# A change to a kernel

A Trainium2 kernel in raw Bass. Each change is traced through the code before it is run; then its result is given, and at the end why.

## The inputs

From the reference program:

~~~python
kernel_name = 'mk_audio_tower_d1_tok_audfeat1024_r4_c34dae'
~~~

The reference program's inputs, by name, type and shape:

~~~text
x: float32 [16, 750, 256]
L0_tok_conv_w: float32 [256, 256, 2]
L0_tok_conv_b: float32 [256]
L0_tok_fusion_ln_w: float32 [256]
L0_tok_fusion_ln_b: float32 [256]
L0_tok_final_ln_w: float32 [256]
L0_tok_final_ln_b: float32 [256]
L0_attn_Wqkv: float32 [256, 768]
L0_attn_bqkv: float32 [768]
L0_attn_Wproj: float32 [256, 256]
L0_attn_bproj: float32 [256]
L0_attn_w1: float32 [1, 32]
L0_attn_b1: float32 [32]
L0_attn_w2: float32 [32, 16]
L0_attn_b2: float32 [16]
L0_attn_c_param: float32 []
L0_attn_L_multiplier: float32 []
L0_ffn_Wq: float32 [16, 256, 16]
L0_ffn_Wk: float32 [16, 256, 16]
L0_ffn_Wv: float32 [16, 256, 16]
L0_ffn_gate_W: float32 [256, 8]
L0_ffn_W1: float32 [8, 256, 1024]
L0_ffn_b1: float32 [8, 1024]
L0_ffn_W2: float32 [8, 1024, 256]
L0_ffn_b2: float32 [8, 256]
L0_ffn_ln1_g: float32 [256]
L0_ffn_ln1_b: float32 [256]
L0_ffn_ln2_g: float32 [256]
L0_ffn_ln2_b: float32 [256]
~~~

## The kernel

This version passes the check below. Parts that the changes do not touch are left out, as marked.

~~~python
import concourse.bass as bass
from concourse import mybir
from concourse.alu_op_type import AluOpType as ALU
from contextlib import ExitStack
F32 = mybir.dt.float32
BF16 = mybir.dt.bfloat16
I32 = mybir.dt.int32
U32 = mybir.dt.uint32
ACT = mybir.ActivationFunctionType
AX_X = mybir.AxisListType.X
B, T_IN, C = 16, 750, 256
T = T_IN // 2
R = 125
NT = T // R
TILES = B * NT
KC = C // 128
H = 16
HD = C // H
W = 32
E = 8
FF = 4 * C
# ... lines 22 to 29 left out
def count(b, per, c):
    i, off, ways = b
    const = off * per + c
    return const if i is None else i * (ways * per) + const
def wait(eng, sem, value):
    if not isinstance(value, int) or value > 0:
        eng.wait_ge(sem, value)
def wait_alone(eng, *pairs):
    pairs = [(sem, value) for sem, value in pairs if not isinstance(value, int) or value > 0]
    if any(not isinstance(value, int) for _, value in pairs):
        pairs = [(sem, value if isinstance(value, int) else eng.to_reg(value)) for sem, value in pairs]
        eng.wait_ge(pairs[0][0], 1)
    for sem, value in pairs:
        eng.wait_ge(sem, value)
def skewed(eng, steps, prelude=None, ways=2):
    def body(b, lane):
        for k, step in steps:
            if b[0] is not None or 0 <= b[1] - k < B:
                step(before(b, k), (lane - k) % ways)
# ... lines 49 to 58 left out
def lane_count(b, per, c):
    i, off, ways = b
    const = off // ways * per + c
    return const if i is None else i * per + const
def before(b, n=1):
    return (b[0], b[1] - n, b[2])
def after(b):
    return before(b, -1)
def rows(b, j=0, n=1):
    at = count(b, NT, j)
    return slice(at, at + n) if isinstance(at, int) else bass.ds(at, n)
def row(b, j):
    at = count(b, NT, j)
    return at
class Memory:
    def __init__(self, nc, ctx, tag):
        self.nc, self.ctx, self.tag, self.sems = nc, ctx, tag, []
# ... lines 76 to 80 left out
    def sb(self, name, shape, dt=F32):
        return self.ctx.enter_context(self.nc.sbuf_tensor(f"{self.tag}_{name}", shape, dt))
    def ps(self, name, shape, dt=F32):
        return self.ctx.enter_context(self.nc.psum_tensor(f"{self.tag}_{name}", shape, dt))
    def sem(self, name):
        self.sems.append(self.nc.alloc_semaphore(f"{self.tag}_{name}"))
        return self.sems[-1]
def constants(nc, mem):
    ident = mem.sb("ident", [128, 128])
    neghalf = mem.sb("neghalf", [128, NT])
    eps = mem.sb("eps", [128, NT])
    set_done, sel_done = mem.sem("set_done"), mem.sem("sel_done")
    with nc.Block() as block:
        @block.gpsimd
        def _(pool):
            pool.memset(neghalf[:, :], -0.5)
            pool.memset(eps[:, :], LN_EPS)
            pool.memset(ident[:, :], 0.0).then_inc(set_done, 1)
            pool.wait_ge(set_done, 1)
            pool.affine_select(out=ident[:, :], in_=ident[:, :], compare_op=ALU.not_equal, fill=1.0,
                               base=0, pattern=[[-1, 128]], channel_multiplier=1).then_inc(sel_done, 1)
    return ident, neghalf, eps
def tokenize(nc, ident, neghalf, eps, hid, nd_dram, bias_dram, x, conv_w, conv_b, g_fuse, b_fuse, g_fin, b_fin,
# ... lines 104 to 109 left out
    with ExitStack() as ctx:
# ... lines 111 to 114 left out
        xin = m.sb("xin", [R, 2, NT, 2 * C])
# ... lines 116 to 135 left out
        x_in = [m.sem(f"x_in{n}") for n in range(2)]
        x_rows = x.rearrange("b t c -> (b t c)").rearrange("(g r c) -> r g c", r=R, c=2 * C)
# ... lines 138 to 157 left out
        block = ctx.enter_context(nc.Block())
        @block.sync
        def _(sp):
            def load(b, par):
                wait_alone(sp, (xt_full, count(b, NT, -NT)),
                               (skip_sum, count(b, 1, -1)))
                sp.dma_start(xin[:, par, :, :], x_rows[:, rows(b, 0, NT), :]).then_inc(x_in[par], 16)
            def chunk_load(c, par):
                wait_alone(sp, (hidden_done, count(c, 1, -1)))
                for g in range(G):
                    r0 = count(c, STEP, g * PR)
                    r_ = slice(r0, r0 + STEP) if isinstance(r0, int) else bass.ds(r0, STEP)
                    src = nd_dram[r_, :].rearrange("(a r) c -> a (r c)", a=1)
# ... lines 171 to 337 left out
        def _(pool):
# ... lines 339 to 341 left out
                def step(b, par):
                    wait_alone(pool, (aggr, count(b, NT, NT)))
                    pool.tensor_tensor(ve[:, par, :], mv[:, par, :, 1], eps[0:R, :], ALU.add).then_inc(eps_done, 1)
                    wait_alone(pool, (eps_done, count(b, 1, 1)))
                    pool.tensor_tensor(rs[:, par, :], ve[:, par, :], neghalf[0:R, :], ALU.pow).then_inc(rstd_done, 1)
# ... lines 347 to 358 left out
            for i in range(NT):
                pool.iota(rel[:, SEG[i]:SEG[i + 1]], [[-1, R * (i + 1)]], base=R * i, channel_multiplier=1,
                          allow_small_or_imprecise_dtypes=True)
                pool.iota(pos[:, i:i + 1], [[0, 1]], base=R * i, channel_multiplier=1,
                          allow_small_or_imprecise_dtypes=True)
# ... lines 364 to 369 left out
def attention(nc, ident, neghalf, eps, hid, first, wq_in, wk_in, wv_in, scale, bias, tail):
    tag = "a" if first else "f"
    with ExitStack() as ctx:
        m = Memory(nc, ctx, tag)
        XW = NT * R
        wqk = m.sb("wqk", [128, KC, 2 * C])
        wv = m.sb("wv", [128, KC, C])
# ... lines 377 to 409 left out
        p_o = m.ps("p_o", [128, 512])
        p_m = m.ps("p_m", [128, 512])
        S = {n: m.sem(n) for n in (
            "consts_in", "ones_set", "gaps_zeroed", "table_ready", "zeros_set", "mean_scaled", "shift_made", "no_bias", "wqk_ready", "bias_scaled", "stats", "aggr", "eps_added", "rstd", "normed", "xt_full", "xt_ready",
            "qk_full", "f_ready", "part0", "residual1", "part1", "part2", "v_full", "v_ready", "scored", "biased",
# ... lines 415 to 430 stand in the diff
        PAIRS = [range(j, min(j + 2, NT)) for j in range(0, NT, 2)]
        NP = len(PAIRS)
        block = ctx.enter_context(nc.Block())
        @block.sync
        def _(sp):
            for k in range(KC):
                for n, w_ in enumerate((wq_in, wk_in, wv_in)):
                    dst = wv[:, k, :] if n == 2 else w_stage[k][:, n * C:(n + 1) * C]
                    if not first:
                        dst = dst.rearrange("p (h d) -> p h d", d=HD)
# ... lines 441 to 444 left out
            def stacks(b, par):
                for blk in range(2 * KC):
# ... lines 447 to 449 left out
                    to, parts = (qs, Q_PARTS) if blk < KC else (ks, K_PARTS)
                    at = blk % KC * (H // KC)
# ... lines 452 to 465 stand in the diff
                    pb = before(b)
                    wait_alone(sp, (S2["summed"], count(pb, 1, 1)))
                    sp.dma_start(tail["y_rows"][:, rows(pb, 0, NT), :], y[:, 1 - par, :, :]).then_inc(y_out[1 - par], 16)
                    wait_alone(sp, (S2["resid_added"], count(pb, 1, 1)))
                    sp.dma_start(tail["h_rows"][:, rows(pb, 0, NT), :], hid[:, rows(pb, 0, NT), :]
                                 ).then_inc(h_out[1 - par], 16)
            run_batches(sp, lambda: stacks((None, 0, 2), 0), body)
            if not first:
                sp.wait_ge(S2["summed"], B)
                sp.dma_start(tail["y_rows"][:, (B - 1) * NT:B * NT, :], y[:, 1, :, :]).then_inc(y_out[1], 16)
                sp.wait_ge(S2["resid_added"], B)
                sp.dma_start(tail["h_rows"][:, (B - 1) * NT:B * NT, :],
                             hid[:, (B - 1) * NT:B * NT, :]).then_inc(h_out[1], 16)
# ... lines 479 to 485 stand in the diff
            def take_bank():
                if "by" in shared:
# ... lines 488 to 538 left out
            def weigh(b, par, h):
# ... lines 540 to 550 left out
                for s in range(NT):
                    at = (0, XW, 2 * XW - R)[s]
# ... lines 553 to 597 left out
            def body(b, par, prologue, epilogue):
# ... lines 599 to 635 left out
        def _(dve):
# ... lines 637 to 680 left out
            def normalize(b, par, g):
# ... lines 682 to 692 left out
                dst = y[:, par, :, g * 4 * HD:(g + 1) * 4 * HD].rearrange("p j (q d) -> p j q d", q=4)
# ... lines 694 to 716 left out
                dve.tensor_copy(tail["logits"][:, rows(b, 0, NT), :],
                                p_m[0:R, 0:NT * E].rearrange("p (j e) -> p j e", e=E)).then_inc(S["out_added"], 1)
# ... lines 719 to 725 left out
            def body(b, par, prologue, epilogue):
                nxt, last = after(b), before(b)
# ... lines 728 to 778 left out
        def _(act):
# ... lines 780 to 829 left out
            def body(b, par, prologue, epilogue):
                for n in range(H):
                    if epilogue:
                        for step, arg in epi.get(n, []):
                            step(before(b), 1 - par, arg)
                    for step, arg in own.get(n, []):
                        step(b, par, arg)
                    if prologue:
                        for step, arg in pro.get(n, []):
                            step(after(b), 1 - par, arg)
                    if n == 14 and (b[0] is not None or b[1] < B - 2):
                        norm_scale(before(b, -2), par, 0)
                    exponentiate(b, par, n)
                    probs_back(b, par, n - 1)
# ... lines 844 to 858 left out
        def _(pool):
# ... lines 860 to 881 left out
            def output_bias(b, par, _):
                wait_alone(pool, (S["out_added"], count(b, NP, NP)))
                hb = hid[:, rows(b, 0, NT), :]
                pool.tensor_tensor(hb, hb, over_tiles(ob), ALU.add).then_inc(S["tail_done"], 1)
            def root_y(b, par, _):
                wait_alone(pool, (S2["aggr_y"], count(b, NT, NT)))
                pool.tensor_tensor(y_ve[:, :], y_mv[:, :, 1], eps[0:R, :], ALU.add).then_inc(S2["eps_y"], 1)
                wait_alone(pool, (S2["eps_y"], count(b, 1, 1)),
                                 (S2["normed_y"], count(b, NT, 0)))
                pool.tensor_tensor(y_rs[:, :], y_ve[:, :], neghalf[0:R, :], ALU.pow).then_inc(S2["rstd_y"], 1)
            def shift(b, par, _):
# ... lines 893 to 903 stand in the diff
                pool.tensor_tensor(yb, yb, over_tiles(ob), ALU.mult).then_inc(S2["gained"], 1)
                wait_alone(pool, (S2["gained"], count(b, 1, 1)))
                pool.tensor_tensor(yb, yb, xr[:, par, :, :], ALU.add).then_inc(S2["summed"], 1)
            def add_residual(b, par, _):
                wait_alone(pool, (S2["summed"], count(b, 1, 1)))
                hb = hid[:, rows(b, 0, NT), :]
                pool.tensor_tensor(hb, hb, y[:, par, :, :], ALU.add).then_inc(S2["resid_added"], 1)
# ... lines 911 to 915 left out
            def body(b, par, prologue, epilogue):
                ahead = b[0] is not None or b[1] < B - 2
                for n in range(H):
                    if prologue:
                        for step, arg in pro.get(n, []):
                            step(after(b), 1 - par, arg)
                    if epilogue:
                        for step, arg in epi.get(n, []):
# ... lines 924 to 942 stand in the diff
                pool.wait_ge(S["consts_in"], 16 * N_CONST)
                pool.wait_ge(S["zeros_set"], 1)
# ... lines 945 to 960 left out
        for par in range(2):
# ... lines 962 to 968 left out
def attend_with(nc, ident, neghalf, eps, hid, bias, bias_dram, wqkv, bqkv, wproj, bproj):
# ... lines 970 to 973 left out
    def mask_table(pool, table_in, table_ready):
        for q in range(4):
            pool.wait_ge(table_in[q], 16)
            for i in range(NT):
                diag = bias[:, q * 4:(q + 1) * 4, SEG[i] + R * i:SEG[i + 1]]
                pool.affine_select(out=diag, in_=diag, compare_op=ALU.is_ge, fill=NEG, base=0,
                                   pattern=[[0, 4], [-1, R]], channel_multiplier=1).then_inc(table_ready, 1)
    def load(sp, qkb, vb, ob, ob2, wo, wg, consts_in):
        for n in range(2 * KC):
            sp.dma_start(qkb[:, n:n + 1], bqkv[n * 128:(n + 1) * 128].rearrange("(h d a) -> d h a", d=HD, a=1),
                         allow_slow_non_contiguous=True).then_inc(consts_in, 16)
        for vec, sb in ((bqkv[2 * C:3 * C], vb), (bproj, ob)):
            sp.dma_start(sb[:, :], vec.rearrange("(a c) -> a c", a=1).to_broadcast([R, C])).then_inc(consts_in, 16)
        sp.dma_start(wo[:, :, :], wproj.rearrange("(k p) n -> p k n", p=128)).then_inc(consts_in, 16)
    cols = [lambda k, n=n: wqkv[k * 128:(k + 1) * 128, n * C:(n + 1) * C] for n in range(3)]
# ... lines 989 to 995 stand in the diff
        zeroed, masked = m.sem("zeroed"), m.sem("masked")
        with nc.Block() as block:
            @block.gpsimd
            def _(pool):
                pool.memset(mask[:, :], 0.0).then_inc(zeroed, 1)
                pool.wait_ge(zeroed, 1)
                for i in range(NT):
                    diag = mask[:, SEG[i] + R * i:SEG[i + 1]]
                    pool.affine_select(out=diag, in_=diag, compare_op=ALU.is_ge, fill=NEG, base=0,
                                       pattern=[[-1, R]], channel_multiplier=1).then_inc(masked, 1)
        def load(sp, qkb, vb, ob, ob2, wo, wg, consts_in):
            for vec, sb in ((g1, ob), (b1, ob2)):
                sp.dma_start(sb[:, :], vec.rearrange("(a c) -> a c", a=1).to_broadcast([R, C])).then_inc(consts_in, 16)
            sp.dma_start(wg[:, :, :], gate_w.rearrange("(k p) n -> p k n", p=128)).then_inc(consts_in, 16)
        cols = [lambda k, w=w: w[:, k * 128:(k + 1) * 128, :].rearrange("h p d -> p h d") for w in (wq, wk, wv)]
        attention(nc, ident, neghalf, eps, hid, False, *cols, float(C) ** -0.5,
# ... lines 1012 to 1027 stand in the diff
        NC_ = -(-N_TOK // SLOT)
        eid = m.sb("eid", [R, TILES, E])
        upper = m.sb("upper", [R, 128])
        ones = m.sb("ones", [R, 128])
        top = m.sb("top", [R, 2, TILES])
        lg2 = m.sb("lg2", [R, TILES, E])
        eq = m.sb("eq", [R, TILES, E])
# ... lines 1035 to 1041 left out
        onesg = m.sb("onesg", [128, TILES])
        steps = m.sb("steps", [128, E, NC_])
        over = m.sb("over", [128, E, NC_])
        ntile = m.sb("ntile", [128, E])
        tend = m.sb("tend", [128, E])
# ... lines 1047 to 1079 stand in the diff
                      allow_small_or_imprecise_dtypes=True).then_inc(pool_set, 1)
            pool.memset(upper[:, :], 1.0).then_inc(pool_set, 1)
            pool.memset(ones[:, :], 1.0).then_inc(pool_set, 1)
            pool.memset(onesg[:, :], 1.0).then_inc(pool_set, 1)
            pool.iota(steps[:, :, :], [[0, E], [SLOT, NC_]], base=0, channel_multiplier=0,
# ... lines 1085 to 1130 stand in the diff
            def step(ins):
# ... lines 1132 to 1149 stand in the diff
            step(dve.tensor_scalar(esum[:, :], ediff[:, :], 1.0, None, ALU.add))
            step(dve.reciprocal(weights[:, 0, :], esum[:, :]))
            step(dve.tensor_tensor(weights[:, 1, :], ediff[:, :], weights[:, 0, :], ALU.mult))
            dve.wait_ge(ranked, 1)
            step(dve.tensor_copy(total[:, :, :], p_total[:, :].rearrange("p (g e) -> p g e", e=E)))
# ... lines 1155 to 1164 left out
            step(dve.tensor_tensor(slot[:, :, :], p_rank[0:R, :].rearrange("p (g e) -> p g e", e=E),
                                   incl[0:R, :, :], ALU.add))
            step(dve.tensor_tensor(slot[:, :, :], slot[:, :, :], base[0:R, :].rearrange("p (a e) -> p a e", a=1)
                                   .to_broadcast([R, TILES, E]), ALU.add))
# ... lines 1169 to 1201 stand in the diff
        res = m.sb("res", [SLOT, 2, C])
        p_x = m.ps("p_x", [128, 512])
# ... lines 1204 to 1228 stand in the diff
                wait(pe, x_in[par], lane_count(t, 16, 16))
                wait(pe, xt_ready, count(t, 1, 0))
                for k in range(KC):
                    mm = pe.transpose(p_x[:, k * 128:(k + 1) * 128], xin[:, par, k * 128:(k + 1) * 128], ident[:, :])
                mm.then_inc(xt_full, 1)
            def layer1(t, par):
                e = expert(pe, t)
                wait(pe, xt_ready, count(t, 1, 1))
# ... lines 1237 to 1250 left out
            def layer2(t, par):
                e = expert(pe, t)
                wait(pe, y_ready, count(t, 1, -1))
                for f in range(FT):
                    if f == 0:
                        wait(pe, ht0_ready, count(t, 1, 1))
                    if f == FT // 2:
                        wait(pe, ht1_ready, count(t, 1, 1))
# ... lines 1259 to 1267 stand in the diff
                transpose_h(t, par)
            pe.wait_ge(weights_in, n_weights)
            transpose_x((None, 0, 2), 0)
            slot_tiles(pe, body)
# ... lines 1272 to 1278 stand in the diff
                    act.activation(hT[:, par, n * FT // 2:(n + 1) * FT // 2, :].rearrange("p f s -> p (f s)"),
                                   p_t[n][:, :], ACT.Relu).then_inc(done, 1)
# ... lines 1281 to 1290 stand in the diff
                dve.tensor_copy(xT[:, par, :, :].rearrange("p k s -> p (k s)"), p_x[:, 0:C]).then_inc(xt_ready, 1)
            def add_b1(t, par):
                e = expert(dve, t)
                for n in range(2):
                    wait(dve, h_full, count(t, 2, n + 1))
                    wait(dve, ht_full, count(t, 2, -2))
                    dve.tensor_tensor(hid[:, par, n * HALF:(n + 1) * HALF], p_h[n][:, :],
                                      b1[:, bass.ds(e * FF + n * HALF, HALF)], ALU.add).then_inc(h_ready, 1)
            def result(t, par):
                e = expert(dve, t)
                wait(dve, y_full, count(t, 1, 1))
# ... lines 1302 to 1329 stand in the diff
    with ExitStack() as ctx:
        m = Memory(nc, ctx, "comb")
        gain, shift = m.sb("gain", [R, C]), m.sb("shift", [R, C])
        WAYS = 4
# ... lines 1334 to 1338 left out
        consts_in, weighted, mixed, stats, aggr, eps_added, rstd, normed, gained, shifted, summed = (
            m.sem(n) for n in ("consts_in", "weighted", "mixed", "stats", "aggr", "eps_added", "rstd", "normed",
                               "gained", "shifted", "summed"))
        x_in = [m.sem(f"x_in{n}") for n in range(WAYS)]
        out_done = [m.sem(f"out_done{n}") for n in range(WAYS)]
        e_rows = moe_dram[0:2 * N_TOK, :].rearrange("(c g r) d -> r c g d", c=2, r=R)
        h_rows = h_dram.rearrange("(g r) c -> r g c", r=R)
        o_rows = out.rearrange("b t c -> (b t) c").rearrange("(g r) c -> r g c", r=R)
        block = ctx.enter_context(nc.Block())
        @block.sync
        def _(sp):
            for vec, sb in ((g2, gain), (b2, shift)):
                sp.dma_start(sb[:, :], vec.rearrange("(a c) -> a c", a=1).to_broadcast([R, C])).then_inc(consts_in, 16)
            def load(b, lane):
                wait_alone(sp, (summed, count(b, 1, 1 - WAYS)))
                for c in range(2):
                    sp.dma_start(eo[:, lane, c, :, :], e_rows[:, c, rows(b, 0, NT), :]).then_inc(x_in[lane], 16)
                sp.dma_start(hy[:, lane, :, :], h_rows[:, rows(b, 0, NT), :]).then_inc(x_in[lane], 16)
            skewed(sp, [(0, load)], ways=WAYS)
        @block.scalar
        def _(act):
            def store(b, lane):
                wait(act, summed, count(b, 1, 1))
                act.dma_start(o_rows[:, rows(b, 0, NT), :], acc[:, lane, :, :]).then_inc(out_done[lane], 16)
            skewed(act, [(0, store)], ways=WAYS)
            for n in range(WAYS):
                act.wait_ge(out_done[n], 16 * B // WAYS)
# ... lines 1366 to 1395 left out
        def _(pool):
            def over_tiles(v):
                return v[:, :].rearrange("p (a c) -> p a c", a=1).to_broadcast([R, NT, C])
            def root(b, lane):
                wait_alone(pool, (aggr, count(b, NT, NT)))
                pool.tensor_tensor(ve[:, lane, :], mv[:, lane, :, 1], eps[0:R, :], ALU.add).then_inc(eps_added, 1)
                wait_alone(pool, (eps_added, count(b, 1, 1)))
                pool.tensor_tensor(rs[:, lane, :], ve[:, lane, :], neghalf[0:R, :], ALU.pow).then_inc(rstd, 1)
            def affine(b, lane):
                ab = acc[:, lane, :, :]
                wait_alone(pool, (normed, count(b, NT, NT)))
                pool.tensor_tensor(ab, ab, over_tiles(gain), ALU.mult).then_inc(gained, 1)
                wait_alone(pool, (gained, count(b, 1, 1)))
# ... lines 1409 to 1419 stand in the diff
        w2s = m.sb("w2s", [128, E * FT * C])
        b1s = m.sb("b1s", [SLOT, E * FF])
        b2s = m.sb("b2s", [SLOT, E * C])
        weights_in, biases_in = m.sem("weights_in"), m.sem("biases_in")
        def load_weights(queue, experts_):
            for e in experts_:
                queue.dma_start(w1s[:, :, e * FF:(e + 1) * FF], w1[e].rearrange("(k p) f -> p k f", p=128)
                             ).then_inc(weights_in, 16)
                queue.dma_start(w2s[:, e * FT * C:(e + 1) * FT * C].rearrange("p (f c) -> p f c", c=C),
                             w2[e].rearrange("(f p) c -> p f c", p=128)).then_inc(weights_in, 16)
        def load_biases(queue):
# ... lines 1431 to 1438 stand in the diff
    def dram(name, shape):
        return nc.dram_tensor(name, shape, F32, kind="Internal").ap()
    nd_dram = dram("nd_scratch", (128, CAUSAL))
# ... lines 1442 to 1448 stand in the diff
        logits = m.sb("logits", [R, TILES, E])
        ident, neghalf, eps = constants(nc, m)
        with ExitStack() as held:
            hid = Memory(nc, held, "held").sb("hid", [R, TILES, C])
# ... lines 1453 to 1460 stand in the diff
        "L0_attn_b1", "L0_attn_w2", "L0_attn_b2", "L0_attn_c_param", "L0_attn_L_multiplier", "L0_ffn_Wq", "L0_ffn_Wk",
        "L0_ffn_Wv", "L0_ffn_gate_W", "L0_ffn_W1", "L0_ffn_b1", "L0_ffn_W2", "L0_ffn_b2", "L0_ffn_ln1_g",
# ... lines 1463 to 1480 left out
~~~

## The check

Each version is built for the chip and then run in the instruction-level simulator with its race detector on. The run must end, and the outputs must be finite and agree with the reference within bounds. A version can fail by a data race, a semaphore race, a deadlock, NaN or inf, wrong values, a read of memory that it has not written, or a refusal by the build. The simulator fills memory that was never written with NaN and refuses most reads of bytes that still belong to an earlier tile.

## Change 1, to the kernel above

~~~diff
--- before.py
+++ after.py
@@ -415,16 +415,12 @@
             "exped", "pt_full", "ptx_ready", "pty_ready", "weighed", "o_evac", "o_back", "recip", "y_ready",
             "yt_full", "yt_ready", "out_full", "out_added", "tail_done")}
         S2 = {} if first else {n: m.sem(n) for n in ("stats_y", "aggr_y", "eps_y", "rstd_y", "normed_y", "gained",
-                                                     "shifted", "summed", "resid_added", "ids_set",
-                                                     "empty_set")}
+                                                     "shifted", "summed", "resid_added")}
         stacked = [m.sem(f"stacked{n}") for n in range(2)]
         table_in = [m.sem(f"table_in{n}") for n in range(4)] if first else None
         y_out = [m.sem(f"y_out{n}") for n in range(2)]
         h_out = [m.sem(f"h_out{n}") for n in range(2)]
         if not first:
-            empty = m.sb("empty", [SLOT, 2, CLEAR, ROWW])
-            id_step = m.sb("id_step", [SLOT, CLEAR], I32)
-            cleared = [m.sem(f"cleared{n}") for n in range(2)]
             y_st, y_mv = m.sb("y_st", [R, NT, 6]), m.sb("y_mv", [R, NT, 2])
             y_ve, y_rs = m.sb("y_ve", [R, NT]), m.sb("y_rs", [R, NT])
         N_CONST = tail["n_const"]
@@ -452,14 +448,7 @@
                     for r, c in enumerate(parts):
                         sp.dma_start(to[par][r * HD:(r + 1) * HD, at:at + H // KC, :],
                                      part[c][:, blk, :]).then_inc(stacked[n], 16)
-            def clear(b, par):
-                wait_alone(sp, (S2["ids_set"], count(b, 1, 1)))
-                at = count(b, CLEAR, 0)
-                at = slice(at, at + CLEAR) if isinstance(at, int) else bass.ds(at, CLEAR)
-                sp.dma_start(tail["slot_rows"][:, at, :], empty[:, par, :, :]).then_inc(cleared[par], 16)
             def body(b, par, prologue, epilogue):
-                if not first:
-                    clear(b, par)
                 if prologue:
                     stacks(after(b), 1 - par)
                 if epilogue and not first:
@@ -479,7 +468,6 @@
                 for n in range(2):
                     sp.wait_ge(y_out[n], 16 * B // 2)
                     sp.wait_ge(h_out[n], 16 * B // 2)
-                    sp.wait_ge(cleared[n], 16 * B // 2)
         @block.tensor
         def _(pe):
             shared = {}
@@ -893,11 +881,6 @@
                 wait_alone(pool, (S["normed"], count(b, NT, NT)),
                                  (S2["summed"], count(b, 1, -1)))
                 pool.tensor_tensor(xr[:, par, :, :], xn[:, :, :], over_tiles(ob2), ALU.add).then_inc(S2["shifted"], 1)
-            def number(b, par):
-                ids = empty[:, par, :, C].bitcast(I32)
-                wait_alone(pool, (S2["ids_set"], count(b, 1, 2)),
-                                 (cleared[par], lane_count(b, 16, 16)))
-                pool.tensor_tensor(ids, ids, id_step[:, :], ALU.add).then_inc(S2["ids_set"], 1)
             def gain(b, par, _):
                 yb = y[:, par, :, :]
                 wait_alone(pool, (S2["normed_y"], count(b, NT, NT)))
@@ -924,19 +907,10 @@
                             step(before(b), 1 - par, arg)
                     if ahead and n == 12:
                         root(before(b, -2), par, 0)
-                if not first and ahead:
-                    number(b, par)
             def start():
                 if not first:
                     pool.memset(qkb[:, :], 0.0).then_inc(S["no_bias"], 1)
                     pool.memset(vb[:, :], 0.0).then_inc(S["no_bias"], 1)
-                    pool.memset(empty[:, :, :, 0:C], 0.0).then_inc(S2["empty_set"], 1)
-                    pool.iota(id_step[:, :], [[0, CLEAR]], base=2 * CLEAR * SLOT, channel_multiplier=0
-                              ).then_inc(S2["empty_set"], 1)
-                    pool.wait_ge(S2["empty_set"], 2)
-                    for n in range(2):
-                        pool.iota(empty[:, n, :, C].bitcast(I32), [[SLOT, CLEAR]], base=DUMP + n * CLEAR * SLOT,
-                                  channel_multiplier=1).then_inc(S2["ids_set"], 1)
                 for n in range(2):
                     pool.memset(vx[n][:, :, :, HD:VW], 1.0).then_inc(S["ones_set"], 1)
                 pool.memset(zeros[:, :], 0.0).then_inc(S["zeros_set"], 1)
@@ -989,7 +963,7 @@
     attention(nc, ident, neghalf, eps, hid, True, *cols, float(HD) ** -0.5,
               lambda h, i: bias[:, h, SEG[i]:SEG[i + 1]],
               {"load": load, "n_const": 5 * KC + 3, "load_table": load_table, "mask_table": mask_table})
-def attend_in_ffn(nc, ident, neghalf, eps, hid, logits, y_dram, h_dram, slots_dram, wq, wk, wv, gate_w, g1, b1):
+def attend_in_ffn(nc, ident, neghalf, eps, hid, logits, y_dram, h_dram, wq, wk, wv, gate_w, g1, b1):
     with ExitStack() as ctx:
         m = Memory(nc, ctx, "mask")
         mask = m.sb("mask", [R, CAUSAL])
@@ -1012,16 +986,13 @@
                   lambda h, i: mask[:, SEG[i]:SEG[i + 1]],
                   {"load": load, "n_const": 3 * KC + 3, "logits": logits,
                    "y_rows": y_dram.rearrange("(g r) c -> r g c", r=R),
-                   "h_rows": h_dram.rearrange("(g r) c -> r g c", r=R),
-                   "slot_rows": slots_dram.rearrange("(t p) c -> p t c", p=SLOT)})
+                   "h_rows": h_dram.rearrange("(g r) c -> r g c", r=R)})
 N_TOK = B * T
 SLOT = 128
 SLOT_TILES = (2 * N_TOK + E * (SLOT - 1)) // SLOT
-ROWW = C + 1
 DUMP = 2 * N_TOK
 N_RES = DUMP + SLOT_TILES * SLOT
-CLEAR = -(-SLOT_TILES // B)
-def route(nc, logits, weights, expert_of, y_dram, slots_dram, load_weights, load_biases):
+def route(nc, logits, weights, expert_of, src, dst, load_weights, load_biases):
     with ExitStack() as ctx:
         m = Memory(nc, ctx, "route")
         GE = TILES * E
@@ -1047,33 +1018,30 @@
         base = m.sb("base", [128, E])
         slot, picked = lg2, eq
         slotf = m.sb("slotf", [R, 2, TILES])
-        sloti = m.sb("sloti", [R, 2, TILES], U32)
-        dest = m.sb("dest", [R, 2, TILES], I32)
+        tile_of = m.sb("tile_of", [R, 2, TILES])
+        row_of = m.sb("row_of", [R, 2, TILES])
+        pair_id = m.sb("pair_id", [R, 2, TILES])
+        row_no = m.sb("row_no", [R, SLOT])
+        tile_no = m.sb("tile_no", [R, SLOT_TILES])
+        unused = m.sb("unused", [SLOT, SLOT_TILES])
+        found = m.sb("found", [SLOT, SLOT_TILES])
+        other = m.sb("other", [SLOT, SLOT_TILES])
+        source = m.sb("source", [SLOT, SLOT_TILES])
+        NB = 8
+        in_row = m.sb("in_row", [R, NB, SLOT])
+        in_tile = m.sb("in_tile", [R, NB, SLOT_TILES])
         tid = m.sb("tid", [1, SLOT_TILES, E])
         past = tid
         texp = m.sb("texp", [1, SLOT_TILES])
-        NB = 6
-        EARLY, EVERY = 3, 7
-        ybuf = [[m.sb(f"ybuf{c}{n}", [R, ROWW]) for n in range(NB)] for c in range(2)]
+        EARLY = 3
         p_rank = m.ps("p_rank", [128, GE])
         p_total = m.ps("p_total", [128, GE])
-        dve_step, pool_set, chosen, ranked, exp_done, slots_ready, dest_set = (m.sem(n) for n in (
-            "dve_step", "pool_set", "chosen", "ranked", "exp_done", "slots_ready", "dest_set"))
-        y_copied = m.sem("y_copied")
-        y_in = [m.sem(f"y_in{n}") for n in range(NB)]
-        sent = [[m.sem(f"sent{c}{n}") for n in range(NB)] for c in range(2)]
-        y_rows = y_dram.rearrange("(g r) c -> g r c", r=R)
+        p_ids = m.ps("p_ids", [SLOT, 512])
+        dve_step, pool_set, chosen, ranked, exp_done, placed, added = (m.sem(n) for n in (
+            "dve_step", "pool_set", "chosen", "ranked", "exp_done", "placed", "added"))
         block = ctx.enter_context(nc.Block())
         def over_experts(v):
             return v.rearrange("p (g a) -> p g a", a=1).to_broadcast([v.shape[0], v.shape[1], E])
-        @block.sync
-        def _(sp):
-            for g in range(TILES):
-                n = g % NB
-                if g >= NB:
-                    sp.wait_ge(sent[0][n], 16 * (g // NB))
-                    sp.wait_ge(y_copied, g - NB + 1)
-                sp.dma_start(ybuf[0][n][:, 0:C], y_rows[g]).then_inc(y_in[n], 16)
         @block.gpsimd
         def _(pool):
             pool.iota(eid[:, :, :], [[0, TILES], [1, E]], base=-E, channel_multiplier=0,
@@ -1085,46 +1053,37 @@
                       allow_small_or_imprecise_dtypes=True).then_inc(pool_set, 1)
             pool.iota(tid[:, :, :], [[1, SLOT_TILES], [0, E]], base=0, channel_multiplier=0,
                       allow_small_or_imprecise_dtypes=True).then_inc(pool_set, 1)
-            pool.iota(dest[:, :, :], [[N_TOK, 2], [R, TILES]], base=0, channel_multiplier=1).then_inc(pool_set, 1)
-            pool.wait_ge(pool_set, 7)
+            pool.iota(pair_id[:, :, :], [[N_TOK, 2], [R, TILES]], base=1, channel_multiplier=1,
+                      allow_small_or_imprecise_dtypes=True).then_inc(pool_set, 1)
+            pool.iota(row_no[:, :], [[1, SLOT]], base=0, channel_multiplier=0,
+                      allow_small_or_imprecise_dtypes=True).then_inc(pool_set, 1)
+            pool.iota(tile_no[:, :], [[1, SLOT_TILES]], base=0, channel_multiplier=0,
+                      allow_small_or_imprecise_dtypes=True).then_inc(pool_set, 1)
+            pool.iota(unused[:, :], [[SLOT, SLOT_TILES]], base=DUMP + 1, channel_multiplier=1,
+                      allow_small_or_imprecise_dtypes=True).then_inc(pool_set, 1)
+            pool.wait_ge(pool_set, 10)
             pool.affine_select(out=upper[:, :], in_=upper[:, :], compare_op=ALU.is_gt, fill=0.0, base=0,
                                pattern=[[1, 128]], channel_multiplier=-1).then_inc(pool_set, 1)
-            pool.wait_ge(slots_ready, 1)
-            for g in range(TILES):
-                n = g % NB
-                for c in range(2):
-                    pool.wait_ge(dest_set, 2 * g + c + 1)
-                    if c == 0:
-                        pool.wait_ge(y_in[n], 16 * (g // NB + 1))
-                    else:
-                        pool.wait_ge(y_copied, g + 1)
-                    pool.indirect_dma_start(out=slots_dram, out_offset=bass.IndirectOffsetOnAxis(
-                        ap=sloti[:, c, g:g + 1], axis=0), in_=ybuf[c][n][:, :], in_offset=None).then_inc(sent[c][n], 16)
-            for n in range(NB):
-                for c in range(2):
-                    pool.wait_ge(sent[c][n], 16 * (TILES // NB))
         @block.scalar
         def _(act):
             load_weights(act, range(EARLY))
             act.wait_ge(chosen, 2)
             act.activation(ediff[:, :], ediff[:, :], ACT.Exp).then_inc(exp_done, 1)
-            for g in range(TILES):
-                n = g % NB
-                act.wait_ge(y_in[n], 16 * (g // NB + 1))
-                if g >= NB:
-                    act.wait_ge(sent[1][n], 16 * (g // NB))
-                act.activation(ybuf[1][n][:, 0:C], ybuf[0][n][:, 0:C], ACT.Copy).then_inc(y_copied, 1)
-                if g % EVERY == EVERY - 1 and g // EVERY < E - EARLY:
-                    load_weights(act, [EARLY + g // EVERY])
-                if g == EVERY * (E - EARLY):
-                    load_biases(act)
+            load_weights(act, range(EARLY, E))
+            load_biases(act)
         @block.tensor
         def _(pe):
             pe.wait_ge(chosen, 1)
-            pe.wait_ge(pool_set, 8)
+            pe.wait_ge(pool_set, 11)
             b2 = both[:, :, :].rearrange("p g e -> p (g e)")
             pe.matmul(p_rank[:, :], upper[:, :], b2, start=True, stop=True)
             pe.matmul(p_total[:, :], ones[:, :], b2, start=True, stop=True).then_inc(ranked, 1)
+            for g in range(TILES):
+                for c in range(2):
+                    u = 2 * g + c
+                    pe.wait_ge(placed, 2 * u + 2)
+                    pe.matmul(p_ids[:, 0:SLOT_TILES], in_row[:, u % NB, :], in_tile[:, u % NB, :],
+                              start=(u == 0), stop=(u == 2 * TILES - 1)).then_inc(added, 1)
         @block.vector
         def _(dve):
             n_steps = [0]
@@ -1132,18 +1091,18 @@
                 ins.then_inc(dve_step, 1)
                 n_steps[0] += 1
                 dve.wait_ge(dve_step, n_steps[0])
-            dve.wait_ge(pool_set, 8)
-            src = logits[:, :, :]
+            dve.wait_ge(pool_set, 11)
+            left = logits[:, :, :]
             for c in range(2):
-                step(dve.tensor_reduce(top[:, c, :], src, axis=AX_X, op=ALU.max))
-                step(dve.tensor_tensor(eq[:, :, :], src, over_experts(top[:, c, :]), ALU.is_equal))
+                step(dve.tensor_reduce(top[:, c, :], left, axis=AX_X, op=ALU.max))
+                step(dve.tensor_tensor(eq[:, :, :], left, over_experts(top[:, c, :]), ALU.is_equal))
                 step(dve.tensor_tensor(eq[:, :, :], eq[:, :, :], eid[:, :, :], ALU.mult))
                 step(dve.tensor_reduce(idx[:, c, :], eq[:, :, :], axis=AX_X, op=ALU.min))
                 step(dve.tensor_tensor(hot[:, c, :, :], eid[:, :, :], over_experts(idx[:, c, :]), ALU.is_equal))
                 if c == 0:
                     step(dve.scalar_tensor_tensor(out=lg2[:, :, :], in0=hot[:, 0, :, :], scalar=-BIG,
-                                                  in1=src, op0=ALU.mult, op1=ALU.add))
-                    src = lg2[:, :, :]
+                                                  in1=left, op0=ALU.mult, op1=ALU.add))
+                    left = lg2[:, :, :]
             dve.tensor_tensor(both[:, :, :], hot[:, 0, :, :], hot[:, 1, :, :], ALU.add).then_inc(chosen, 1)
             dve.tensor_tensor(ediff[:, :], top[:, 1, :], top[:, 0, :], ALU.subtract).then_inc(chosen, 1)
             dve.wait_ge(exp_done, 1)
@@ -1169,33 +1128,51 @@
             for c in range(2):
                 step(dve.tensor_tensor(picked[:, :, :], hot[:, c, :, :], slot[:, :, :], ALU.mult))
                 step(dve.tensor_reduce(slotf[:, c, :], picked[:, :, :], axis=AX_X, op=ALU.add))
-            dve.tensor_copy(sloti[:, :, :], slotf[:, :, :]).then_inc(slots_ready, 1)
+            step(dve.tensor_scalar(tile_of[:, :, :], slotf[:, :, :], 1.0 / SLOT, (0.5 - SLOT / 2) / SLOT,
+                                   ALU.mult, ALU.add))
+            step(dve.tensor_scalar(tile_of[:, :, :], tile_of[:, :, :], float(2 ** 23), None, ALU.add))
+            step(dve.tensor_scalar(tile_of[:, :, :], tile_of[:, :, :], float(-2 ** 23), None, ALU.add))
+            step(dve.scalar_tensor_tensor(out=row_of[:, :, :], in0=tile_of[:, :, :], scalar=float(-SLOT),
+                                          in1=slotf[:, :, :], op0=ALU.mult, op1=ALU.add))
+            for g in range(TILES):
+                for c in range(2):
+                    u = 2 * g + c
+                    if u >= NB:
+                        dve.wait_ge(added, u - NB + 1)
+                    dve.tensor_scalar(in_row[:, u % NB, :], row_no[:, :], row_of[:, c, g:g + 1], None,
+                                      ALU.is_equal).then_inc(placed, 1)
+                    dve.tensor_scalar(in_tile[:, u % NB, :], tile_no[:, :], tile_of[:, c, g:g + 1],
+                                      pair_id[:, c, g:g + 1], ALU.is_equal, ALU.mult).then_inc(placed, 1)
             step(dve.tensor_tensor(past[:, :, :], tid[:, :, :], tend[0:1, :].rearrange("p (a e) -> p a e", a=1)
                                    .to_broadcast([1, SLOT_TILES, E]), ALU.is_ge))
             step(dve.tensor_reduce(texp[:, :], past[:, :, :], axis=AX_X, op=ALU.add))
             step(dve.tensor_scalar(expert_of[:, :], texp[:, :], float(E - 1), None, ALU.min))
-            for g in range(TILES):
-                n = g % NB
-                for c in range(2):
-                    if g >= NB:
-                        dve.wait_ge(sent[c][n], 16 * (g // NB))
-                    dve.tensor_copy(ybuf[c][n][:, C:ROWW].bitcast(I32), dest[:, c, g:g + 1]).then_inc(dest_set, 1)
+            dve.wait_ge(added, 2 * TILES)
+            step(dve.tensor_copy(found[:, :], p_ids[:, 0:SLOT_TILES]))
+            step(dve.scalar_tensor_tensor(out=other[:, :], in0=found[:, :], scalar=0.0, in1=unused[:, :],
+                                          op0=ALU.is_equal, op1=ALU.mult))
+            step(dve.tensor_tensor(other[:, :], other[:, :], found[:, :], ALU.add))
+            step(dve.tensor_scalar(dst[:, :], other[:, :], -1.0, None, ALU.add))
+            step(dve.tensor_scalar(source[:, :], found[:, :], N_TOK + 0.5, float(-N_TOK), ALU.is_gt, ALU.mult))
+            step(dve.tensor_tensor(source[:, :], source[:, :], found[:, :], ALU.add))
+            step(dve.tensor_scalar(src[:, :], source[:, :], -1.0, 0.0, ALU.add, ALU.max))
 def slot_tiles(eng, body):
-    first, last = 2, 1 + (SLOT_TILES - 3) % 2
+    first, last = 2, 3 + (SLOT_TILES - 5) % 2
     for n in range(first):
-        body((None, n, 2), n % 2, False)
+        body((None, n, 2), n % 2, SLOT_TILES - 1 - n)
     with eng.Fori(0, (SLOT_TILES - first - last) // 2) as i:
         for par in range(2):
-            body((i, first + par, 2), par, False)
+            body((i, first + par, 2), par, last + 1 - par)
     for n in range(SLOT_TILES - last, SLOT_TILES):
-        body((None, n, 2), n % 2, n == SLOT_TILES - 1)
-def experts(nc, ident, w1, w2, b1, b2, expert_of, slots_dram, out_dram, weights_in, n_weights, biases_in, n_biases):
+        body((None, n, 2), n % 2, SLOT_TILES - 1 - n)
+def experts(nc, ident, w1, w2, b1, b2, expert_of, src, dst, y_dram, out_dram, weights_in, n_weights, biases_in, n_biases):
     FT = FF // 128
     HALF = FF // 2
     with ExitStack() as ctx:
         m = Memory(nc, ctx, "moe")
-        xin = m.sb("xin", [SLOT, 2, ROWW])
-        ids = m.sb("ids", [SLOT, 2], I32)
+        xin = m.sb("xin", [SLOT, 2, C])
+        takes = m.sb("takes", [SLOT, 2], U32)
+        goes = m.sb("goes", [SLOT, 2], U32)
         xT = m.sb("xT", [128, 2, KC, SLOT])
         hid = m.sb("hid", [SLOT, 2, FF])
         hT = m.sb("hT", [128, 2, FT, SLOT])
@@ -1204,25 +1181,17 @@
         p_h = [m.ps(f"p_h{n}", [128, 512]) for n in range(2)]
         p_t = [m.ps(f"p_t{n}", [128, 512]) for n in range(2)]
         p_y = [m.ps(f"p_y{n}", [128, 512]) for n in range(2)]
-        xt_full, xt_ready, h_full, h_ready, ht_full, ht0_ready, ht1_ready, y_full, y_ready, ids_ready = (
+        xt_full, xt_ready, h_full, h_ready, ht_full, ht0_ready, ht1_ready, y_full, y_ready, takes_ready, goes_ready = (
             m.sem(n) for n in ("xt_full", "xt_ready", "h_full", "h_ready", "ht_full", "ht0_ready", "ht1_ready",
-                               "y_full", "y_ready", "ids_ready"))
+                               "y_full", "y_ready", "takes_ready", "goes_ready"))
         x_in = [m.sem(f"x_in{n}") for n in range(2)]
         sent = [m.sem(f"sent{n}") for n in range(2)]
-        x_rows = slots_dram.rearrange("(t p) c -> p t c", p=SLOT)
         block = ctx.enter_context(nc.Block())
         def at(b, width=1, per=1):
             v = count(b, per, 0)
             return slice(v, v + width) if isinstance(v, int) else bass.ds(v, width)
         def expert(eng, t):
             return eng.value_load(expert_of[0:1, at(t)], min_val=0, max_val=E - 1)
-        @block.sync
-        def _(sp):
-            def load(t, par, is_last):
-                wait_alone(sp, (xt_full, count(t, 1, -1)),
-                               (ids_ready, count(t, 1, -1)))
-                sp.dma_start(xin[:, par, :], x_rows[:, at(t), :]).then_inc(x_in[par], 16)
-            slot_tiles(sp, load)
         @block.tensor
         def _(pe):
             def transpose_x(t, par):
@@ -1259,9 +1228,9 @@
                     mm = pe.matmul(p_y[par][:, 0:C], hT[:, par, f, :], w2[:, bass.ds((e * FT + f) * C, C)],
                                    start=(f == 0), stop=(f == FT - 1))
                 mm.then_inc(y_full, 1)
-            def body(t, par, is_last):
+            def body(t, par, left):
                 layer1(t, par)
-                if not is_last:
+                if left:
                     transpose_x(after(t), 1 - par)
                 if t[0] is not None or t[1] > 0:
                     layer2(before(t), 1 - par)
@@ -1272,7 +1241,7 @@
             layer2((None, SLOT_TILES - 1, 2), (SLOT_TILES - 1) % 2)
         @block.scalar
         def _(act):
-            def body(t, par, is_last):
+            def body(t, par, left):
                 for n, done in enumerate((ht0_ready, ht1_ready)):
                     wait(act, ht_full, count(t, 2, n + 1))
                     wait(act, y_full, count(t, 1, -1))
@@ -1281,10 +1250,12 @@
             slot_tiles(act, body)
         @block.vector
         def _(dve):
-            def keep_ids(t, par):
-                wait(dve, x_in[par], lane_count(t, 16, 16))
+            def keep_takes(t, par):
+                wait(dve, x_in[par], lane_count(t, 16, 0))
+                dve.tensor_copy(takes[:, par:par + 1], src[:, at(t)]).then_inc(takes_ready, 1)
+            def keep_goes(t, par):
                 wait(dve, sent[par], lane_count(t, 16, 0))
-                dve.tensor_copy(ids[:, par:par + 1], xin[:, par, C:ROWW].bitcast(I32)).then_inc(ids_ready, 1)
+                dve.tensor_copy(goes[:, par:par + 1], dst[:, at(t)]).then_inc(goes_ready, 1)
             def x_back(t, par):
                 wait(dve, xt_full, count(t, 1, 1))
                 wait(dve, h_full, count(t, 2, -2))
@@ -1302,28 +1273,43 @@
                 wait(dve, sent[par], lane_count(t, 16, 0))
                 dve.tensor_tensor(res[:, par, :], p_y[par][:, 0:C], b2[:, bass.ds(e * C, C)],
                                   ALU.add).then_inc(y_ready, 1)
-            def body(t, par, is_last):
+            def body(t, par, left):
                 add_b1(t, par)
-                if not is_last:
+                if left:
                     x_back(after(t), 1 - par)
                 if t[0] is not None or t[1] > 0:
                     result(before(t), 1 - par)
-                if not is_last:
-                    keep_ids(after(t), 1 - par)
+                if left >= 3:
+                    keep_takes(before(t, -3), 1 - par)
+                keep_goes(t, par)
+            for n in range(3):
+                keep_takes((None, n, 2), n % 2)
             dve.wait_ge(biases_in, n_biases)
-            keep_ids((None, 0, 2), 0)
             x_back((None, 0, 2), 0)
             slot_tiles(dve, body)
             result((None, SLOT_TILES - 1, 2), (SLOT_TILES - 1) % 2)
         @block.gpsimd
         def _(pool):
-            def send(t, par, is_last):
+            def gather(t, par):
+                wait_alone(pool, (takes_ready, count(t, 1, 1)),
+                                 (xt_full, count(t, 1, -1)))
+                pool.indirect_dma_start(out=xin[:, par, :], out_offset=None, in_=y_dram,
+                                        in_offset=bass.IndirectOffsetOnAxis(ap=takes[:, par:par + 1], axis=0)
+                                        ).then_inc(x_in[par], 16)
+            def send(t, par):
                 wait_alone(pool, (y_ready, count(t, 1, 1)),
-                                 (ids_ready, count(t, 1, 1)))
+                                 (goes_ready, count(t, 1, 1)))
                 pool.indirect_dma_start(out=out_dram, out_offset=bass.IndirectOffsetOnAxis(
-                    ap=ids[:, par:par + 1].bitcast(U32), axis=0), in_=res[:, par, :], in_offset=None
-                    ).then_inc(sent[par], 16)
-            slot_tiles(pool, send)
+                    ap=goes[:, par:par + 1], axis=0), in_=res[:, par, :], in_offset=None).then_inc(sent[par], 16)
+            def body(t, par, left):
+                if left >= 2:
+                    gather(before(t, -2), par)
+                if t[0] is not None or t[1] > 0:
+                    send(before(t), 1 - par)
+            gather((None, 0, 2), 0)
+            gather((None, 1, 2), 1)
+            slot_tiles(pool, body)
+            send((None, SLOT_TILES - 1, 2), (SLOT_TILES - 1) % 2)
             for n in range(2):
                 pool.wait_ge(sent[n], 16 * ((SLOT_TILES + 1 - n) // 2))
 def combine(nc, neghalf, eps, weights, moe_dram, h_dram, out, g2, b2):
@@ -1409,11 +1395,13 @@
                 pool.tensor_tensor(ab, ab, over_tiles(shift), ALU.add).then_inc(shifted, 1)
             pool.wait_ge(consts_in, 32)
             skewed(pool, [(1, affine), (0, root)], ways=WAYS)
-def mixture(nc, ctx, ident, neghalf, eps, logits, y_dram, h_dram, slots_dram, moe_dram, out, w1, b1, w2, b2, g2, be2):
+def mixture(nc, ctx, ident, neghalf, eps, logits, y_dram, h_dram, moe_dram, out, w1, b1, w2, b2, g2, be2):
     m = Memory(nc, ctx, "mix")
     FT = FF // 128
     weights = m.sb("weights", [R, 2, TILES])
     expert_of = m.sb("expert_of", [1, SLOT_TILES], I32)
+    src = m.sb("src", [SLOT, SLOT_TILES], U32)
+    dst = m.sb("dst", [SLOT, SLOT_TILES], U32)
     with ExitStack() as inner:
         m = Memory(nc, inner, "mixw")
         w1s = m.sb("w1s", [128, KC, E * FF])
@@ -1431,8 +1419,8 @@
             for vec, sb in ((b1, b1s), (b2, b2s)):
                 queue.dma_start(sb[:, :], vec.rearrange("(a e) f -> a (e f)", a=1).to_broadcast([SLOT, sb.shape[1]])
                              ).then_inc(biases_in, 16)
-        route(nc, logits, weights, expert_of, y_dram, slots_dram, load_weights, load_biases)
-        experts(nc, ident, w1s, w2s, b1s, b2s, expert_of, slots_dram, moe_dram, weights_in, 32 * E, biases_in, 32)
+        route(nc, logits, weights, expert_of, src, dst, load_weights, load_biases)
+        experts(nc, ident, w1s, w2s, b1s, b2s, expert_of, src, dst, y_dram, moe_dram, weights_in, 32 * E, biases_in, 32)
     combine(nc, neghalf, eps, weights, moe_dram, h_dram, out, g2, be2)
 def build(nc, x, conv_w, conv_b, fuse_w, fuse_b, fin_w, fin_b, a_wqkv, a_bqkv, a_wproj, a_bproj, a_w1, a_b1, a_w2, a_b2,
           a_c, a_l, f_wq, f_wk, f_wv, f_gate, f_w1, f_b1, f_w2, f_b2, f_g1, f_be1, f_g2, f_be2, out):
@@ -1442,7 +1430,6 @@
     bias_dram = dram("bias_scratch", (H, 128, CAUSAL))
     y_dram = dram("y_scratch", (N_TOK, C))
     h_dram = dram("h_scratch", (N_TOK, C))
-    slots_dram = dram("slots_scratch", (B * CLEAR * SLOT, ROWW))
     moe_dram = dram("moe_scratch", (N_RES, C))
     with ExitStack() as ctx:
         m = Memory(nc, ctx, "all")
@@ -1453,8 +1440,8 @@
             tokenize(nc, ident, neghalf, eps, hid, nd_dram, bias_dram, x, conv_w, conv_b, fuse_w, fuse_b, fin_w, fin_b,
                      a_w1, a_b1, a_w2, a_b2, a_c, a_l)
             attend(nc, ident, neghalf, eps, hid, bias_dram, a_wqkv, a_bqkv, a_wproj, a_bproj)
-            attend_in_ffn(nc, ident, neghalf, eps, hid, logits, y_dram, h_dram, slots_dram, f_wq, f_wk, f_wv, f_gate, f_g1, f_be1)
-        mixture(nc, ctx, ident, neghalf, eps, logits, y_dram, h_dram, slots_dram, moe_dram, out,
+            attend_in_ffn(nc, ident, neghalf, eps, hid, logits, y_dram, h_dram, f_wq, f_wk, f_wv, f_gate, f_g1, f_be1)
+        mixture(nc, ctx, ident, neghalf, eps, logits, y_dram, h_dram, moe_dram, out,
                 f_w1, f_b1, f_w2, f_b2, f_g2, f_be2)
 _INS = ["x", "L0_tok_conv_w", "L0_tok_conv_b", "L0_tok_fusion_ln_w", "L0_tok_fusion_ln_b", "L0_tok_final_ln_w",
         "L0_tok_final_ln_b", "L0_attn_Wqkv", "L0_attn_bqkv", "L0_attn_Wproj", "L0_attn_bproj", "L0_attn_w1",
~~~

### Trace

1. Hunks, in order.
 - Attention: `S2` loses `ids_set` and `empty_set`. `empty`, `id_step`, `cleared`, `clear`, `number`, their start-up fills and the final `cleared` wait go.
 - Signatures: `slots_dram`, `slot_rows`, `ROWW` and `CLEAR` go.
 - `route`: `sloti`, `dest`, `ybuf`, the SP block, the pool scatter and the ACT copies go. `tile_of`, `row_of`, `pair_id`, `row_no`, `tile_no`, `unused`, `found`, `other`, `source`, `in_row`, `in_tile` and PSUM `p_ids` come in, with semaphores `placed` and `added`. `pool_set` thresholds become 10 and 11.
 - DVE in `route`: `src` is renamed `left`; slot numbers split into tile and row; 96 one-hot pairs; then `dst` and `src` are computed.
 - `slot_tiles`: `last` changes, and the body gets a count `left`.
 - `experts`: `xin` narrows to C; `takes`, `goes`, `takes_ready` and `goes_ready` come in; the SP load becomes `gather` on the pool queue.
 - `mixture` and `build`: `src` and `dst` are U32 [128, SLOT_TILES]; arguments change.

2. Constants. T = 375, TILES = 48, N_TOK = 6000. SLOT_TILES = (12000 + 1016) // 128 = 101. DUMP = 12000, N_RES = 12000 + 12928 = 24928.

3. Attention removals. `clear` waited on `ids_set`, `number` waited on `cleared`, and the ending waited on `cleared`; all three go together. `y_out` and `h_out` are still awaited at 16 * B // 2, so `y_dram` has landed before `route` and `experts`. Nothing printed still names the removed semaphores.

4. `pool_set`. Seven increments came before the old wait. `dest` leaves and four iotas arrive, so 10; the `affine_select` makes 11. PE and DVE both wait for 11, so `pair_id`, `row_no`, `tile_no` and `unused` are written before use. The counts close.

5. Space. The removed `ybuf` was 12 * 1028 = 12336 bytes per partition. `in_row` is 4096 and `in_tile` is 3232; `row_no` and five 404-byte rows add about 2.5 KiB, the [R, 2, TILES] tiles under 1 KiB net, `src` and `dst` 808. The total does not grow. `p_ids` is 2 KiB of PSUM beside two 1536-byte tensors, so three banks suffice.

6. The one-hot ring. Does `in_row[:, u % NB, :]` get overwritten while PE reads it? At u = 8 DVE waits `added` >= 1, which is matmul 0 complete; at u = 95 it waits >= 88, which is matmul 87, the same slot 7. PE waits `placed` >= 2u + 2: 2 at u = 0, 192 at u = 95. DVE increments `placed` twice per u. The ring closes.
 Operand shapes: lhsT [125, 128], rhs [125, 101], output [128, 101], inside one bank. `start` is true only at u = 0, so the `first_mm` clear covers that bank once, and the rest accumulate as the Trainium skill's PSUM page describes. The read of `p_ids` waits `added` >= 96. No DVE read of `p_ids` overlaps a matmul.

7. `tile_of` and `row_of` were finished under `step`, which waits on `dve_step`. Legal and ordered.

8. Pair numbers. `pair_id` = 1 + 6000c + 125g + r. For c = 1 it is at least 6001, so `found` > 6000.5 subtracts 6000. `src` is then 125g + r, and `dst` is 6000c + 125g + r. An empty slot has `found` = 0, giving `dst` = 12000 + 128t + p and `src` = max(-1, 0) = 0. Bounds hold: 24927 is the last row. Correct provided every used slot is found.

9. The tile split. Is `tile_of` floor(slot / 128) for every slot? The first line gives (slot - 63.5) / 128. The second adds 2**23, the third subtracts 2**23, each stored as fp32 in its own instruction.
 - Slot 200: 1.06640625. 8388609.066 rounds at spacing 1 to 8388609, so 1. Row 72. Right.
 - Slot 128: 0.50390625. 8388608.504 rounds to 8388609, so 1. Right.
 - Slot 127: 0.49609375, giving 0. Right.
 - Slot 0: -0.49609375. The sum is 8388607.50390625, which lies below 2**23, where fp32 spacing is 0.5. It rounds to 8388607.5, and the subtraction leaves -0.5. Wrong.
 - Slot 31: -0.25390625 is nearer -0.5 than 0, so -0.5. Slot 32: -0.24609375 gives 0.
 So slots 0 to 31 get `tile_of` = -0.5 and `row_of` = slot + 64.

10. Are slots 0 to 31 used? The former code fed `slotf` straight into `sloti` as a row index of `slots_dram`, where row 0 is tile 0, and `upper` is strict (`is_gt`), giving an exclusive rank. Part of the `base` computation is left out, but `texp` counts `tend` values at or below each tile number, so the first non-empty expert starts at tile 0. With 12000 pairs over eight experts, at least one real pair sits in each of slots 0 to 31 unless that expert is nearly empty.

11. Effect. `in_tile` compares `tile_no` (0, 1, ..., 100) with -0.5, never equal, so up to 32 pairs add nothing to `p_ids`. Slots 0 to 31 of tile 0 have `found` = 0. Their `dst` is 12000 + p, a dump row. No slot has `dst` equal to the lost pair's row, so those rows of `moe_dram` below 12000 are never written. `combine` loads all of them through `e_rows = moe_dram[0:2 * N_TOK, :]`. `moe_dram` is an Internal scratch tensor with no other printed writer. Never-written memory holds NaN.

12. `slot_tiles`. `last` = 3 + 96 % 2 = 3; the loop makes 48 trips over tiles 2 to 97, and the tail is 98, 99, 100. In the loop `left` is 4 or 3; at tiles 96 and 97 the true values are 4 and 3. `keep_takes` at `left` >= 3 reaches tile 100 at t = 97, and `gather` at `left` >= 2 reaches 100 at t = 98. Counts close.

13. `takes` and `goes`. `keep_takes` for tile 2 waits `x_in[0]` >= 16 (gather 0 landed); for tile 5 it waits `x_in[1]` >= 32. `gather` for t = 2 waits `takes_ready` >= 3 and `xt_full` >= 1, so `xin` slot 0 has been consumed. `keep_goes` for t = 2 waits `sent[0]` >= 16; `send(0)` needs `y_ready` 1, from DVE body 1, before `keep_goes(2)`. Final waits are 16 * 51 and 16 * 50. Each lane has one DMA in flight, so no fill mixes.

14. Deadlock check at t = 3. Pool gather(5) needs `takes_ready` 6, from DVE body 2, which needs gather(3) from pool body 1; then `send(2)` needs `result(2)` in DVE body 3, whose `x_back(4)` needs gather(4) from pool body 2. All lie earlier, so no cycle.

15. Weighing. Synchronisation, shapes and space close. The split in step 9 fails on every schedule. The lost rows would first be felt as unwritten `moe_dram` rows read in `combine`. The fill makes that NaN, so E is more likely than an explicit refusal (G); finite wrong values (F) would need the scratch to hold finite data. Forecast: NaN.

Verdict before the run: it produces NaN or inf (chance of passing: 5 in 100).

### Result

The version produced NaN or inf.

~~~text
NonfiniteError: moe_scratch has 3072 nan elements, 3.2%
~~~

## Trying a fix

Step 9 found it. The message's 3.2% makes 3072 elements part of 96000, one 375-row load of `moe_scratch`; 3072 / 256 = 12 rows, within the at most 32 lost pairs. The offset `2 ** 23` must keep spacing 1 below it too: `3 * 2 ** 22` does.

~~~diff
--- before.py
+++ after.py
@@ -1131,6 +1131,6 @@
             step(dve.tensor_scalar(tile_of[:, :, :], slotf[:, :, :], 1.0 / SLOT, (0.5 - SLOT / 2) / SLOT,
                                    ALU.mult, ALU.add))
-            step(dve.tensor_scalar(tile_of[:, :, :], tile_of[:, :, :], float(2 ** 23), None, ALU.add))
-            step(dve.tensor_scalar(tile_of[:, :, :], tile_of[:, :, :], float(-2 ** 23), None, ALU.add))
+            step(dve.tensor_scalar(tile_of[:, :, :], tile_of[:, :, :], float(3 * 2 ** 22), None, ALU.add))
+            step(dve.tensor_scalar(tile_of[:, :, :], tile_of[:, :, :], float(-3 * 2 ** 22), None, ALU.add))
             step(dve.scalar_tensor_tensor(out=row_of[:, :, :], in0=tile_of[:, :, :], scalar=float(-SLOT),
                                           in1=slotf[:, :, :], op0=ALU.mult, op1=ALU.add))
~~~

Slot 0 now gives 12582911.504, which rounds to 12582912 and leaves tile 0, row 0. Slot 127 also gives 0, slot 128 gives 1, and no slot is a tie. Every pair then has its row in `moe_dram`. No count, semaphore or space total moves. The remaining risk is a fault in `combine` or in the values that the NaN stopped from showing; steps 12 to 14 make one in the tile loop unlikely. Chance of passing: 91 in 100.

The patched version passed the check.

The pass confirms that the two constants cure the fault: every slot number now splits to a whole tile number, the rows that `combine` loads are finite, and the outputs agree with the reference. It does not test either constant alone, and the patched version was not run on a chip. Nothing of the change is given up: the one-hot search, the gather and their waits stay. The printed lines show no other rounding by a large constant.

## Why change 1 failed

The deciding rule is fp32 arithmetic: adding a large constant rounds to the nearest integer only where the sum lies in a range of spacing 1, and just below 2**23 the spacing is 0.5. With 3 * 2**22 every sum stays between 2**23 and 2**24. Before the change `slotf` was copied whole into `sloti`, so nothing split it.

The Trainium skill's VectorE page gives fp32 compute. A chip would be harmed: `combine` would use whatever the unwritten scratch rows held as expert outputs. That is not run.

The trace in hindsight. Step 9 decided it, by trying slots 0, 31 and 32 instead of only larger ones; step 11 followed the lost pairs to unwritten `moe_dram` rows. The result settles step 10's doubt whether low slots hold real pairs, since some rows were missing. Step 10 rested partly on the left-out `base` lines and on a guess about how full the first expert is. The message names `moe_scratch`, which confirms the reading in step 11. The patched version changes only the two constants, so the ring, the tile counts and the gather order closed in steps 6, 12, 13 and 14 are the same there and passed the simulator.

To carry over. When a change rounds by adding and subtracting a large fp32 constant, evaluate the smallest and the largest input: the constant must leave every sum between 2**23 and 2**24. With 2**23 itself, a negative input gives a sum just below it, where halves are kept.
